# A change to a kernel

A Trainium2 kernel in raw Bass. Each change is traced through the code before it is run; then its result is given, and at the end why.

## The inputs

From the reference program:

~~~python
kernel_name = 'mk_gnn_preln_d4_gnn_r8_8488b8'
~~~

The reference program's inputs, by name, type and shape:

~~~text
x: float32 [6250, 128]
src: int32 [106250]
dst: int32 [106250]
edge_type_8: int32 [106250]
L0_gnn_Wl1: float32 [128, 128]
L0_gnn_bl1: float32 [128]
L0_gnn_Wr1: float32 [128, 128]
L0_gnn_gamma: float32 [128]
L0_gnn_beta: float32 [128]
L0_gnn_Wl2: float32 [128, 128]
L0_gnn_bl2: float32 [128]
L0_gnn_Wr2: float32 [128, 128]
L1_gnn_bases: float32 [2, 4, 128, 128]
L1_gnn_comp: float32 [2, 9, 4]
L1_gnn_root: float32 [2, 128, 128]
L1_gnn_bias: float32 [2, 128]
L2_gnn_W1: float32 [128, 128]
L2_gnn_b1: float32 [128]
L2_gnn_W2: float32 [128, 128]
L2_gnn_b2: float32 [128]
L2_gnn_gamma: float32 [128]
L2_gnn_beta: float32 [128]
L3_gnn_node_anchor: float32 [5, 128]
L3_gnn_attn_w: float32 [5, 128]
L3_gnn_attn_b: float32 [5]
L3_gnn_edge_anchor: float32 [5, 128]
L3_gnn_edge_w: float32 [5, 256]
L3_gnn_edge_b: float32 [5]
~~~

## The kernel

This version passes the check below. Parts that the changes do not touch are left out, as marked.

~~~python
import concourse.bass as bass
from concourse import mybir
from concourse.alu_op_type import AluOpType as ALU
from contextlib import ExitStack
FP = mybir.dt.float32
I32 = mybir.dt.int32
BF = mybir.dt.bfloat16
U8 = mybir.dt.uint8
U16 = mybir.dt.uint16
F8 = mybir.dt.float8e4
ACT = mybir.ActivationFunctionType
AX = mybir.AxisListType
P = 128
N = 6250
E = 106250
NB = 50
# ... lines 17 to 20 left out
COLS = CHUNKS * P
GT = 4
# ... lines 23 to 32 left out
R = 8
A5 = 5
PARTS = 3
B5 = PARTS * A5
D5 = 16
HALO = 48
# ... lines 39 to 42 left out
DENSE = 13
# ... lines 44 to 53 left out
UB = 5
UW = UB * 2 * A5
def gnn_stack(nc, x, src, dst, edge_type, Wl1, bl1, Wr1, gamma0, beta0, Wl2, bl2, Wr2,
# ... lines 57 to 59 left out
    with ctx:
        def sb(name, cols, dt=FP, parts=P):
            return ctx.enter_context(nc.sbuf_tensor(name, [parts, cols], dt))
        def sem(name):
            return ctx.enter_context(nc.semaphore(name))
# ... lines 65 to 71 left out
        dst_rows = dram("dst_rows", [COLS * P], I32)
        adj = dram("adj", [TRASH + (1 << 17), 1], U8)
        X = sb("X", NB * P)
        HA = sb("HA", 2 * NB * P)
        H, A = HA[:, 0:NB * P], HA[:, NB * P:2 * NB * P]
        O = sb("O", NB * P)
        HT = sb("HT", SRCS * PARTS * P // 2)
        T, tail = HT[:, 0:NB * P], HT[:, NB * P:]
        blocks = lambda t: t[:, 0:NB * P].rearrange("p (b f) -> p b f", f=P)
        by_feature = lambda t: t[:, 0:NB * P].rearrange("p (b f) -> p f b", f=P)
        X3, H3, O3, T3 = blocks(X), blocks(H), blocks(O), blocks(T)
        A3 = blocks(A)
        Hs = HT[:, :].bitcast(BF)
        Hs4 = Hs.rearrange("p (b t f) -> p b t f", t=PARTS, f=P)
        adj_tile = [A[:, 0:SRCS * P].bitcast(F8), H[:, 0:SRCS * P].bitcast(F8)]
        adj_zero = O[:, SRCS * P:NB * P]
# ... lines 88 to 116 left out
        G = [GS[:, g * GT * P:(g + 1) * GT * P] for g in range(4)]
        G3 = [t.rearrange("p (j f) -> p j f", f=P) for t in G]
        S = GS[:, 4 * GT * P:]
        S3 = [S[:, i * GT * 2 * P:(i + 1) * GT * 2 * P].rearrange("p (j d) -> p j d", d=2 * P) for i in range(2)]
        S_pair = [S[:, i * 2 * GT * WINDOW:(i + 1) * 2 * GT * WINDOW].rearrange("p (j d) -> p j d", d=WINDOW) for i in range(2)]
        dst_b = [tail[:, i * GT * P:(i + 1) * GT * P].bitcast(I32) for i in range(2)]
# ... lines 123 to 127 left out
        iota = sb("iota", 2 * P)
# ... lines 129 to 148 left out
        in_st, tT = (G[0], G[1]), (G[2], G[3])
        stat = sb("stat", NB)
        stat2 = sb("stat2", NB)
# ... lines 152 to 155 left out
        ext_i = [O[:, a * CHUNKS * EXT:(a + 1) * CHUNKS * EXT].bitcast(I32) for a in range(3)]
        ext3 = [e.rearrange("t (c j) -> t c j", j=EXT) for e in ext_i]
        by_chunk = lambda t: t.rearrange("t (c j) -> t c j", j=EXT)
        cell_key = by_chunk(O[:, 3 * CHUNKS * EXT:3 * CHUNKS * EXT + CHUNKS * EXT // 2].bitcast(U16))
# ... lines 160 to 170 left out
        w_raw = A[:, 0:5 * P].rearrange("p (w f) -> p w f", f=P)
        root_s = A[:, 640:640 + 2 * P].rearrange("p (l o) -> p l o", l=2)
        diag = A[:, 896:896 + 14 * P].rearrange("p (c t) -> p c t", t=P)
        mix = A[:, 2688:2688 + (R + 1) * P].rearrange("p (r f) -> p r f", f=P)
        blk_t = A[:, 3840:3840 + COLS].bitcast(I32)
        blk_f = A[:, 3840 + COLS:3840 + 2 * COLS]
        tile_lo, tile_hi = A[:, 5632:5640], A[:, 5640:5648]
        dst_i, bits_i, mask_i = (H[:, a * COLS:(a + 1) * COLS].bitcast(I32) for a in range(3))
        tmp_i, tmp_f = H[:, 3 * COLS:4 * COLS].bitcast(I32), H[:, 4 * COLS:5 * COLS]
        flag1 = H[:, 5 * COLS:5 * COLS + 16]
        hi_pair = H[:, 5 * COLS + 16:5 * COLS + 16 + COLS // (2 * GT)]
        block_i = H[:, 5 * COLS + 144:5 * COLS + 144 + COLS // GT].bitcast(I32)
# ... lines 183 to 187 left out
        xw_out = [T[:, i * R * P:(i + 1) * R * P] for i in range(4)]
        rest_relation = G[1][:, 0:GT * R].rearrange("p (j r) -> p j r", r=R)
        rest_sel = G[1][:, GT * R:2 * GT * R].rearrange("p (j r) -> p j r", r=R)
        L16 = 4 * GT
        S_l3 = T[:, 0:L16 * P].bitcast(BF).rearrange("p (j d) -> p j d", d=2 * P)
        PRo = T[:, 4096:4096 + NB * 15].rearrange("p (b a) -> p b a", a=15)
        PT = T[:, 4900:4900 + NB * R].rearrange("p (b a) -> p b a", a=R)
# ... lines 195 to 201 stand in the diff
        Qp3 = Qp.rearrange("p (b a) -> p b a", a=B5)
        Q = A[:, 5260:5260 + NB * A5]
        Q3 = Q.rearrange("p (b a) -> p b a", a=A5)
        of_tiles = lambda at, a: A[:, at:at + L16 * a].rearrange("p (j a) -> p j a", a=a)
        p_rows = [of_tiles(5520 + i * L16 * R, R) for i in range(2)]
        z5, y5, d5 = (of_tiles(5800 + i * L16 * A5, A5) for i in (0, 1, 3))
        m5 = A[:, 6120:6120 + L16]
        r5 = A[:, 6136:6136 + L16]
        b5p = A[:, 6152:6152 + L16 * B5 // 2].bitcast(BF).rearrange("p (j a) -> p j a", a=B5)
        products_p = tail[:, 1152:1152 + LOOKED * 245].rearrange("p (j a d) -> p j a d", d=49, a=A5)
        Pp = tail[:, 1888:1888 + NB * B5 // 2].bitcast(BF)
        Pp_part = [Pp[:, t * NB * A5:(t + 1) * NB * A5] for t in range(PARTS)]
        src_rows = tail[:, 2264:2264 + LOOKED * P // 2].bitcast(BF)
        hi_p = tail[:, 2456:2456 + LOOKED * 49].rearrange("p (j d) -> p j d", d=49)
        iota_b = tail[:, 2604:2604 + P].bitcast(BF)
        n5 = [T[:, 5300 + i * NB * A5:5300 + (i + 1) * NB * A5].rearrange("p (b a) -> p b a", a=A5) for i in range(3)]
        zeros = Wcat[0][:, 0:4 * P]
        anchors = Wcat[1][0:UW, 0:UB * P]
        psum = ctx.enter_context(nc.psum_tensor("psum", [P, 8 * 512], FP))
        bank = [psum[:, i * 512:(i + 1) * 512] for i in range(8)]
        by_dst = psum[:, 0:2 * 512]
        b5 = bank[3][:, 0:L16 * A5].rearrange("p (j a) -> p j a", a=A5)
        looked_p = [bank[7][:, 0:245], bank[7][:, 245:490], bank[6][:, 0:245]]
        iota49 = bank[3][:, L16 * A5:L16 * A5 + 49]
# ... lines 226 to 257 left out
        h_ready = sem("h_ready")
# ... lines 259 to 267 left out
        multiplied_d = sem("multiplied_d")
# ... lines 269 to 278 left out
        anchors_clear = sem("anchors_clear")
# ... lines 280 to 302 left out
        dst_in = [sem(f"dst_in{i}") for i in range(2)]
        oht_abs = sem("oht_abs")
# ... lines 305 to 310 left out
        evac_d = sem("evac_d")
# ... lines 312 to 323 left out
        soft_in = sem("soft_in")
        soft_exp = sem("soft_exp")
        soft_mul = sem("soft_mul")
        lo_abs = sem("lo_abs")
        lo_ready = sem("lo_ready")
        ready5 = sem("ready5")
        parts5 = sem("parts5")
# ... lines 331 to 336 stand in the diff
        rest_staged = sem("rest_staged")
        rest_gathered = [sem(f"rest_gathered{z}") for z in range(7)]
        rest_step = [sem(f"rest_step{z}") for z in range(7)]
        rest_windows = sem("rest_windows")
        rest_summed = sem("rest_summed")
        rest_added = sem("rest_added")
        rest_counted = sem("rest_counted")
# ... lines 344 to 350 left out
        HOP1, PROJ, ANCHOR = range(3)
        BY_DVE, BY_ACT = (PROJ,), (HOP1, ANCHOR)
        TO_SAGE1, TO_SAGE2, TO_GIN = range(3)
        blocks_in = lambda i: {PROJ: 2, ANCHOR: UB}.get(i, 1)
        steps_of = lambda i: NB // blocks_in(i)
        steps_before = lambda i, of=range(3): sum(steps_of(l) for l in of if l < i)
# ... lines 357 to 361 left out
        def in_pairs(eng, body):
            body(0, 0, 0)
            body(1, 1, 0)
            with eng.Fori(1, DENSE // 2) as it:
# ... lines 366 to 368 left out
        def in_fours(eng, body, steps):
# ... lines 370 to 372 left out
            with eng.Fori(1, rounds + 1) as it:
# ... lines 374 to 377 left out
        def turn_before(turn, lag):
            return (turn[0], turn[1] - lag) if turn[1] >= lag else (turn[0] - 1, turn[1] - lag + 4)
        def is_block(b, *these):
            return isinstance(b, int) and b in these
        class Chain:
            def __init__(self, eng, sem):
                self.eng, self.sem, self.n = eng, sem, 0
            def __call__(self, ins):
                self.n += 1
                ins.then_inc(self.sem, 1)
# ... lines 388 to 395 left out
        def _(sp):
# ... lines 397 to 408 left out
            def clear_adjacency(first, last, done):
                for g in range(first, last):
                    group = adj[g << 22:(g + 1) << 22, :].rearrange("(p c) o -> p (c o)", p=P)[:, 0:SRCS * GW]
                    sp.dma_start(group.rearrange("p (a c) -> p a c", c=GW),
                                 adj_zero.bitcast(U8).unsqueeze(1).broadcast_to([P, SRCS, GW])).then_inc(done, 16)
# ... lines 414 to 426 left out
            sp.dma_start(X3[:, 0:48, :], x[0:48 * P, :].rearrange("(b p) f -> p b f", p=P)).then_inc(x_in, 16)
            sp.dma_start(X3[0:LAST, 48, :], x[48 * P:N, :]).then_inc(x_in, 16)
# ... lines 429 to 433 left out
            loads += [(root_s, root.rearrange("l i o -> i l o")),
                      (comp_b[:, :], comp.rearrange("l r n -> (l r n)").partition_broadcast(P)),
                      (W1s[:, :], W1), (W2s[:, :], W2)]
            loads += [(row, v.partition_broadcast(P)) for row, v in (
# ... lines 438 to 447 left out
            sp.dma_start(dst_rows.rearrange("(c t p) -> t c p", p=P, c=CHUNKS), ext3[1][:, :, HALO:HALO + P]).then_inc(dst_out, 16)
            def load_adjacency(q, groups):
                for g in groups:
# ... lines 451 to 454 left out
                    if q == TO_GIN and g == 0:
                        sp.wait_ge(combined, 2 * HOP_BLOCKS)
                    if g == 1:
                        sp.wait_ge(split_done, 5 * (q + 1))
                        sp.wait_ge(table_in, (48, 80, 128)[q])
                    elif q * DENSE + g > 1:
                        sp.wait_ge(multiplied_d, q * DENSE + g - (1 if g else 0))
                    tile = adj_tile[g % 2].bitcast(U8)
                    group = adj[g << 22:(g + 1) << 22, :].rearrange("(p c) o -> p (c o)", p=P)
# ... lines 464 to 470 stand in the diff
                        sp.wait_ge(oht_abs, k + 1)
                        sp.dma_start(dst_b[s][:, :], dst_rows[bass.ds(edge, GT * P)].partition_broadcast(P)).then_inc(dst_in[s], 16)
            def store_h(first, last):
                in_table = h_table.rearrange("(b p) f -> p b f", p=P)
                sp.dma_start(in_table[:, first:last, :], H3[:, first:last, :]).then_inc(table_in, 16)
            def store_normed(v, norm, first):
                sp.wait_ge(h_first, first)
                store_h(0, NORM_DVE // 2)
                sp.wait_ge(h_ready, v)
# ... lines 480 to 487 left out
            sp.wait_ge(h_ready, 2)
# ... lines 489 to 497 left out
            def store_first(b, node, place):
                sp.wait_ge(evac_d, steps_before(HOP1) + b + 3)
# ... lines 500 to 502 left out
            with sp.Fori(0, NB // 4) as it:
# ... lines 504 to 508 left out
            sp.dma_start(xw_rows(1, HOP_BLOCKS * P), xw_out[(NB - 1) % 4].rearrange("p (r f) -> p r f", f=P)).then_inc(pads_stored, 16)
            with sp.Fori(0, HOP_BLOCKS) as b:
                sp.wait_ge(hop_evac_d, b + 2)
                sp.sem_inc(sp_turn, 1)
                sp.wait_ge(hop_evac_a, b + 2)
                sp.dma_start(xw_rows(1, sp.snap(b * P, min_val=0, max_val=(HOP_BLOCKS - 1) * P)),
                             xw_out[0].rearrange("p (r f) -> p r f", f=P)).then_inc(hop_stored, 16)
# ... lines 516 to 521 stand in the diff
            for j in range(UB):
                for i, anchor in enumerate((node_anchor, edge_anchor)):
                    row = (2 * j + i) * A5
                    sp.dma_start(anchors[row:row + A5, j * P:(j + 1) * P], anchor).then_inc(anchors_in, 16)
            group_destinations(GROUPS + 4)
            with if_rest(sp):
                sp.wait_ge(rest_table, 2)
                sp.dma_start(q_table.rearrange("(b p) a -> p b a", p=P), Q3).then_inc(rest_table_in, 16)
            sp.wait_ge(evac_d, steps_before(ANCHOR) + steps_of(ANCHOR) // 2 + 2)
            sp.dma_start(out[0:NB // 2 * P, :].rearrange("(b p) f -> p b f", p=P), X3[:, 0:NB // 2, :]).then_inc(stored, 16)
            sp.wait_ge(evac_d, steps_before(ANCHOR) + steps_of(ANCHOR) + 2)
            sp.dma_start(out[NB // 2 * P:48 * P, :].rearrange("(b p) f -> p b f", p=P), X3[:, NB // 2:48, :]).then_inc(stored, 16)
            sp.dma_start(out[48 * P:N, :], X3[0:LAST, 48, :]).then_inc(stored, 16)
            sp.wait_ge(stored, 48)
        @block.gpsimd
        def _(pool):
            nc.gpsimd.iota(iota[:, :], [[1, 2 * P]], base=0, channel_multiplier=0,
                           allow_small_or_imprecise_dtypes=True).then_inc(consts, 1)
            nc.gpsimd.iota(iota_p[:, :], [[0, 1]], base=0, channel_multiplier=1,
                           allow_small_or_imprecise_dtypes=True).then_inc(consts, 1)
            nc.gpsimd.iota(trash_i, [[1, COLS]], base=0, channel_multiplier=1 << 10,
                           allow_small_or_imprecise_dtypes=True).then_inc(consts, 1)
            def gather(to, table, idx, done):
                nc.gpsimd.indirect_dma_start(out=to, out_offset=None, in_=table,
                                             in_offset=bass.IndirectOffsetOnAxis(ap=idx, axis=0)).then_inc(done, 16)
            def gather_pass(l, table):
                with pool.Fori(0, ITERS // 2) as i2:
# ... lines 549 to 582 left out
            def gather_rest(z, *tables):
                with if_rest(pool):
# ... lines 585 to 588 left out
                    with pool.Fori(0, GROUPS) as k:
# ... lines 590 to 610 left out
            nc.gpsimd.memset(O[:, :], 0.0).then_inc(rest_cleared, 1)
            gather_rest(REST_GIN, (h_table, P))
            pool.wait_ge(table_in, 144)
            with pool.Fori(0, ITERS // 2) as i2:
                for u in range(2):
# ... lines 616 to 619 left out
                    for t in range(LOOKED, L16):
# ... lines 621 to 623 left out
        def _(act):
            def sqrt(to, of, v):
                act.wait_ge(to_root, v)
                nc.scalar.activation(to, of, ACT.Sqrt).then_inc(rooted, 1)
            def stage_columns(l, it, u):
                if not is_block(it, 0, 1):
                    act.wait_ge(windows_summed, GROUPS * l + it * 4)
                nc.scalar.activation(stage16[u][:, :], xw_i[:, bass.ds(it * L16, L16)], ACT.Copy).then_inc(idx_staged, 1)
            def evacuate_next(b):
# ... lines 633 to 635 left out
                nc.scalar.activation(A[:, bass.ds(b * P, P)], bank[4][:, 0:P], ACT.Identity,
                                     bias=hop_bias[:, 1:2]).then_inc(hop_evac_a, 1)
            def stage_pass(l):
# ... lines 639 to 646 left out
                with act.Fori((LAG + 1) // 2, ITERS // 2 - 1) as i2:
# ... lines 648 to 654 left out
            def one_hot_rows(it, g, to, used, used_at, meanwhile=None):
                k = it * 4 + g
                act.wait_ge(dst_in[g % 2], 16 * (it * 2 + g // 2 + 1))
                act.wait_ge(used, used_at)
                nc.scalar.activation(to[0], dst_b[g % 2][:, :], ACT.Abs, bias=neg_row[0][:, bass.ds(k, 1)])
                nc.scalar.activation(to[1], dst_b[g % 2][:, :], ACT.Abs, bias=neg_row[1][:, bass.ds(k, 1)]).then_inc(oht_abs, 1)
                if meanwhile:
                    meanwhile()
                act.wait_ge(oht_abs, k + 3)
                nc.scalar.activation(to[0], to[0], ACT.Relu, bias=1.0, scale=-1.0)
                nc.scalar.activation(to[1], to[1], ACT.Relu, bias=1.0, scale=-1.0).then_inc(oht_ready, 1)
            def block_loop(i, stage_block=None, late=None):
                w = width_in(i)
                parts = UW if i == ANCHOR else P
                steps = steps_of(i)
                def body(b, s, turn):
                    n = steps_before(i) + b
                    if stage_block and is_block(b, 0):
                        act.wait_ge(transposed, n + 2)
                        for first in range(2):
                            stage_block(first, first).then_inc(staged_a, 1)
                    act.wait_ge(transposed, n + 3)
                    act.wait_ge(multiplied, n + 1)
                    if i == HOP1:
                        act.wait_ge(evac_d, n + 1)
                    nc.scalar.activation(tT[s][0:parts, 0:w], bank[6 + s][0:parts, 0:w], ACT.Copy).then_inc(t_copied, 1)
                    if stage_block and not is_block(b, steps - 2, steps - 1):
                        stage_block(b + 2, s).then_inc(staged_a, 1)
                    if late and not is_block(b, 0):
                        late(b - 1, 1 - s, turn_before(turn, 1))
                in_fours(act, body, steps)
                if late:
                    late(steps - 1, (steps - 1) % 2, ((steps - 1) // 4, (steps - 1) % 4))
            def normalise(norm):
                act.wait_ge(scales_ready, norm)
                with act.Fori(0, NORM_ACT_STEPS) as it:
                    for j in range(5):
                        b = it * 5 + NORM_DVE + j
                        last = nc.scalar.activation(H[:, bass.ds(b * P, P)], X[:, bass.ds(b * P, P)], ACT.Relu,
                                                    bias=neg_mean[:, bass.ds(b, 1)], scale=stat2[:, bass.ds(b, 1)])
                    last.then_inc(h_act, 1)
            def stage_h(b, s):
                return nc.scalar.activation(in_st[s][:, 0:P], H[:, bass.ds(b * P, P)], ACT.Copy)
            def split(q):
                def middle(c):
                    act.wait_ge(split_rest, 5 * q + c + 1)
                    at = slice(c * 10, min(SRCS, c * 10 + 10))
                    nc.scalar.activation(Hs4[:, at, 1, :], halves_of[c % 2][:, 0:at.stop - at.start, :], ACT.Copy).then_inc(split_mid, 1)
                for c in range(5):
                    at = slice(c * 10, min(SRCS, c * 10 + 10))
                    nc.scalar.activation(Hs4[:, at, 0, :], H3[:, at, :], ACT.Copy).then_inc(split_high, 1)
                    if c:
                        middle(c - 1)
                middle(4)
            def turn_own(q, roots):
                def norm(g):
                    at = bass.ds(g * 4, blocks_of(g))
                    act.wait_ge(to_root, g + roots + 1)
                    nc.scalar.activation(stat2[:, at], stat[:, at], ACT.Sqrt).then_inc(rooted, 1)
                def body(g, s, pair):
                    w = blocks_of(g) * P
                    act.wait_ge(multiplied_d, q * DENSE + g + 1)
# ... lines 717 to 728 left out
            act.sem_inc(oht_abs, 2)
# ... lines 730 to 739 left out
            sqrt(stat2[:, :], stat[:, :], 1)
            normalise(1)
            act.wait_ge(prep_done, 1)
            act.wait_ge(h_act, NORM_ACT_STEPS)
            act.wait_ge(h_ready, 1)
            split(TO_SAGE1)
            turn_own(TO_SAGE1, 1)
            sqrt(sd[:, :], var[:, :], DENSE + 2)
            act.wait_ge(h_ready, 2)
            split(TO_SAGE2)
            turn_own(TO_SAGE2, DENSE + 2)
            sqrt(stat2[:, :], stat[:, :], 2 * DENSE + 3)
            normalise(2)
            def evacuate(m, s, turn):
                act.wait_ge(multiplied, steps_before(HOP1) + m + 3)
                to = xw_out[turn[1]]
                if not is_block(turn[0], 0):
                    act.wait_ge(xw_stored[turn[1]], 16 * turn[0])
                nc.scalar.activation(to[:, 4 * P:8 * P], bank[3 + 2 * s][:, :], ACT.Copy).then_inc(evac_a, 1)
            act.wait_ge(h_ready, 3)
            act.wait_ge(h_act, NORM_ACT_STEPS * 2)
            block_loop(HOP1, stage_h, evacuate)
            stage_pass(0)
            stage_pass(1)
            sqrt(stat2[:, :], stat[:, :], 2 * DENSE + 4)
            normalise(3)
            act.wait_ge(h_ready, 4)
            act.wait_ge(h_act, NORM_ACT_STEPS * 3)
# ... lines 768 to 779 stand in the diff
            def rows_ahead(it, u, g):
                lo = lo_l3[u][:, g * GT:(g + 1) * GT, :]
                def source_distances():
                    act.wait_ge(scattered, 4 if isinstance(it, int) else it * 4 + g - 3)
                    for j in range(GT):
                        last = nc.scalar.activation(lo[:, j, :], iota[:, 0:P], ACT.Abs,
                                                    bias=neg_lo[:, bass.ds(it * L16 + g * GT + j, 1)])
                    last.then_inc(lo_abs, 1)
                one_hot_rows(it, g, [oht_l3[:, g, h, :] for h in range(2)], q_looked, it * 4 + g + 1,
                             source_distances if g < 2 else None)
                if g < 2:
                    act.wait_ge(lo_abs, it * 2 + g + 1)
                    nc.scalar.activation(lo, lo, ACT.Relu, bias=1.0, scale=-1.0).then_inc(lo_ready, 1)
# ... lines 793 to 804 stand in the diff
                    rows_ahead(it + 1, 1 - u, 0)
                    act.wait_ge(soft_in, it + 2)
                    nc.scalar.activation(y5, z5, ACT.Exp).then_inc(soft_exp, 1)
                    stage_16(it + 2, u)
                    rows_ahead(it + 1, 1 - u, 1)
                    copy_sources(it + 1)
                    for g in range(2, 4):
                        rows_ahead(it + 1, 1 - u, g)
            with if_rest(act):
                with act.Fori(0, GROUPS) as k:
                    act.wait_ge(rest_soft, k + 1)
                    nc.scalar.activation(y5[:, 0:GT, :], z5[:, 0:GT, :], ACT.Exp).then_inc(rest_exp, 1)
            act.wait_ge(u_ready, 1)
            block_loop(ANCHOR, lambda b, s: nc.scalar.activation(in_st[s][:, 0:UW], U[:, bass.ds(b * UW, UW)], ACT.Copy))
        @block.tensor
        def _(pe):
# ... lines 821 to 826 left out
            def count_same(n, first, last, width, ahead, behind, first_step):
                for k in range(1, n + 1):
                    pe.wait_ge(same_ready, first_step + k)
                    e = same[k % 2]
                    for i, lo in enumerate(range(first, last, 4)):
# ... lines 832 to 835 left out
                        done = nc.tensor.matmul(bank[behind + i][:, 0:cols], ident_b[:, :], e[:, lo - first:hi - first, HALO - k:HALO - k + P],
                                                start=(k == 1 and ahead != behind), stop=(k == n))
                    done.then_inc(same_used, 1)
# ... lines 839 to 880 left out
            def first_blocks(k, groups):
                return nc.values_load_multi_w_load_instructions(
                    blk_i[0:1, bass.ds(k, groups)], engines=[mybir.EngineType.PE], min_val=0, max_val=NB - 2)[1]
# ... lines 884 to 896 left out
            def sum_pass(l, of_block):
# ... lines 898 to 912 left out
                with pe.Fori(0, LAG) as it:
                    iteration(it, None)
                with pe.Fori(LAG, ITERS) as it:
# ... lines 916 to 918 left out
            def rest_pass(z):
                with if_rest(pe):
                    if z == REST_SAGE1:
                        pe.sem_inc(dense_steps, 5 * DENSE)
                    with pe.Fori(0, GROUPS) as k:
                        pe.wait_ge(rest_gathered[z], 16 * GT * (k + 1))
                        pe.sem_inc(pe_turn, 1)
                        with pe.Fori(0, WINDOWS) as w:
# ... lines 927 to 937 left out
            def multiply(q, between, after=None):
                def body(g, s, pair):
# ... lines 940 to 957 left out
                    if q != TO_GIN:
# ... lines 959 to 973 left out
                    last.then_inc(multiplied_d, 1)
# ... lines 975 to 989 left out
            def gin():
                def hidden(g, s):
                    w = blocks_of(g) * P
                    pe.wait_ge(agg_copied, TO_GIN * DENSE + g + 2)
                    pe.wait_ge(hidden_a, g)
                    nc.tensor.matmul(bank[4][:, 0:w], W1s[:, :], agg_s[s][:, 0:w], start=True, stop=True).then_inc(hidden_d, 1)
                def products(g, s):
                    pe.wait_ge(hidden_a, g + 1)
                    pe.wait_ge(products_d, TO_GIN * DENSE + g)
# ... lines 999 to 1002 left out
                multiply(TO_GIN, {12: hidden, 30: products})
            def block_loop(i, products, first=None):
                w = width_in(i)
                lag = 2 if first else 1
                def body(b, s, turn):
                    n = steps_before(i) + b
                    if i in BY_DVE:
                        pe.wait_ge(staged_d, steps_before(i, BY_DVE) + b + 1)
                    if i in BY_ACT:
                        pe.wait_ge(staged_a, steps_before(i, BY_ACT) + b + 1)
                    pe.wait_ge(t_copied, n + 1)
                    for c in range(0, w, P):
                        last = nc.tensor.transpose(bank[6 + s][:, c:c + P], in_st[s][:, c:c + P], ident[:, :])
                    last.then_inc(transposed, 1)
                    if first and not is_block(b, 0):
                        early(b - 1, 1 - s)
                    if not is_block(b, *range(lag)):
                        product(b - lag, (s + lag) % 2)
                def early(m, s):
                    pe.wait_ge(t_copied, steps_before(i) + m + 3)
                    first(m, s)
                def product(m, s):
                    if not first:
                        pe.wait_ge(t_copied, steps_before(i) + m + 3)
                    pe.wait_ge(evac_d, steps_before(i) + m + 1)
                    products(m, s).then_inc(multiplied, 1)
                in_fours(pe, body, steps_of(i))
                if first:
                    early(steps_of(i) - 1, (steps_of(i) - 1) % 2)
                for m in range(steps_of(i) - lag, steps_of(i)):
                    product(m, m % 2)
# ... lines 1034 to 1050 left out
            block_loop(HOP1, first_products)
# ... lines 1052 to 1063 left out
            block_loop(PROJ, project)
# ... lines 1065 to 1074 left out
            def by_source(u, t):
                return nc.tensor.matmul(bank[2][:, 0:245], lo_l3[u][:, t, :], M_l3[:, t, :],
# ... lines 1077 to 1082 left out
            def add_zeros(start):
                for i, cols in enumerate((4 * P, 4 * P, 245)):
                    last = nc.tensor.matmul(bank[i][:, 0:cols], ident[:, :], zeros[:, 0:cols],
                                            start=start, stop=not start, skip_group_check=True)
                return last
            def turn_sources(it, u):
                pe.wait_ge(lo_ready, it * 2 + 1)
                for j in range(LOOKED):
                    last = nc.tensor.transpose(bank[6][:, j * P:(j + 1) * P], lo_l3[u][:, j, :], ident[:, :])
                last.then_inc(src_turned, 1)
            def look_up_sources(it):
                pe.wait_ge(src_copied, it + 1)
                for j in range(LOOKED):
                    for t in range(PARTS):
                        last = nc.tensor.matmul(looked_p[j], src_rows[:, j * P:(j + 1) * P], Pp_part[t].rearrange("p (a b) -> p a b", a=A5)[:, :, 0:49],
# ... lines 1098 to 1108 stand in the diff
                    it = i2 * 2 + u
                    first = first_blocks(it * 4 + 4, 1)
                    pe.wait_ge(logits_done, it + 2)
                    look_up_logits(it + 1, 1 - u, first)(0)
                    pe.wait_ge(p_taken, it + 1)
                    turn_sources(it + 1, 1 - u)
# ... lines 1115 to 1132 left out
            with if_rest(pe):
                with pe.Fori(0, GROUPS) as k:
# ... lines 1135 to 1137 left out
                    with pe.Fori(0, WINDOWS) as w:
# ... lines 1139 to 1143 left out
            def anchor_sums(m, s):
                nc.tensor.matmul(bank[2 + 2 * s][:, 0:3 * P], tT[s][0:UW, 0:P], anchors[:, 0:3 * P], start=True, stop=True)
                return nc.tensor.matmul(bank[3 + 2 * s][:, 0:(UB - 3) * P], tT[s][0:UW, 0:P], anchors[:, 3 * P:UB * P], start=True, stop=True)
            pe.wait_ge(anchors_in, 16 * 2 * UB)
            block_loop(ANCHOR, anchor_sums)
        @block.vector
        def _(dve):
# ... lines 1151 to 1157 left out
            def root(ins):
                roots[0] += 1
                ins.then_inc(to_root, 1)
                dve.wait_ge(rooted, roots[0])
            def node_sum(ins):
                sums[0] += 1
                ins.then_inc(to_sum, 1)
# ... lines 1165 to 1167 left out
            dve.sem_inc(evac_d, 2)
# ... lines 1169 to 1180 left out
            V.memset(X3[:, 48:NB, :], 0.0).then_inc(cleared, 1)
# ... lines 1182 to 1184 left out
            ch(V.tensor_scalar(ident[:, :], iota[:, 0:P], iota_p[:, :], None, ALU.is_equal))
# ... lines 1186 to 1238 left out
            for half, (lo, hi) in enumerate(((P, 5 * P), (5 * P, COLS))):
                ch(V.tensor_copy(repeat[:, lo:hi], bank[2 + half][:, 0:hi - lo]))
                ins = V.scalar_tensor_tensor(repeat[:, lo:hi], repeat[:, lo:hi], float(P), bank[half][:, 0:hi - lo], ALU.mult, ALU.add)
                ch(ins) if half == 0 else ins.then_inc(repeats_ready, 1)
# ... lines 1243 to 1245 left out
            ch(V.tensor_reduce(tile_lo[:, 0:CHUNKS], raw_f3[1], AX.X, ALU.min))
            ch(V.tensor_reduce(tile_hi[:, 0:CHUNKS], raw_f3[1], AX.X, ALU.max))
# ... lines 1248 to 1252 left out
            def all_row_stats(of):
                with dve.Fori(0, NB // 10) as it:
# ... lines 1255 to 1260 left out
            def layer_norm(taken=0):
                normed[0] += 1
                if taken == 0:
                    all_row_stats(X)
# ... lines 1265 to 1273 left out
                V.tensor_scalar(stat[:, :], total[:, :], 1.0 / NCHANNELS, EPS, ALU.mult, ALU.add).then_inc(to_root, 1)
# ... lines 1275 to 1277 left out
                ch(V.tensor_tensor(H3[:, mine, :], X3[:, mine, :], of_block(mean, mine), ALU.subtract))
                dve.wait_ge(rooted, roots[0])
                ch(V.reciprocal(stat2[:, :], stat2[:, :]))
                V.scalar_tensor_tensor(neg_mean[:, :], mean[:, :], -1.0, stat2[:, :], ALU.mult, ALU.mult).then_inc(scales_ready, 1)
                for at, ready in ((slice(0, NORM_DVE // 2), h_first), (slice(NORM_DVE // 2, NORM_DVE), h_ready)):
                    V.scalar_tensor_tensor(H3[:, at, :], H3[:, at, :], 0.0, of_block(stat2, at), ALU.max, ALU.mult).then_inc(ready, 1)
            def wait_for_normed(v):
                dve.wait_ge(h_ready, v)
# ... lines 1286 to 1352 left out
            class Steps:
                def __init__(self, sem, k, steps, done=0, more=0):
                    self.sem, self.at, self.n, self.steps = sem, k * steps + done, 0, steps + more
                def __call__(self, ins):
                    self.n += 1
                    assert self.n <= self.steps
                    ins.then_inc(self.sem, 1)
# ... lines 1360 to 1414 left out
            def split(of, rest, parts, then):
                split_into(of, rest, [parts[:, :, t * A5:(t + 1) * A5] for t in range(PARTS)], then)
            def split_into(of, rest, parts, then):
                then(V.tensor_copy(parts[0], of))
                then(V.tensor_tensor(rest, of, parts[0], ALU.subtract))
                then(V.tensor_copy(parts[1], rest))
                then(V.tensor_tensor(rest, rest, parts[1], ALU.subtract))
                then(V.tensor_copy(parts[2], rest))
# ... lines 1423 to 1456 left out
            def block_loop(i, evacuate, stage_block=None, lag=1):
                def body(b, s, turn):
                    if stage_block and is_block(b, 0):
                        dve.wait_ge(transposed, steps_before(i) + 2)
                        stage_block(b, s).then_inc(staged_d, 1)
                    if stage_block and not is_block(b, steps_of(i) - 1):
                        dve.wait_ge(transposed, steps_before(i) + b + 2)
                        stage_block(b + 1, 1 - s).then_inc(staged_d, 1)
                    if not is_block(b, *range(lag)):
                        out_of_psum(b - lag, (s + lag) % 2, turn_before(turn, lag))
                def out_of_psum(m, s, turn):
                    dve.wait_ge(multiplied, steps_before(i) + m + 3)
                    evacuate(m, s, turn).then_inc(evac_d, 1)
                in_fours(dve, body, steps_of(i))
                for m in range(steps_of(i) - lag, steps_of(i)):
                    out_of_psum(m, m % 2, (m // 4, m % 4))
                dve.wait_ge(evac_d, steps_before(i) + steps_of(i) + 2)
# ... lines 1474 to 1495 left out
            def sage(q, bias):
# ... lines 1497 to 1520 left out
                def squared_norm(then, g):
# ... lines 1522 to 1531 left out
                    V.scalar_tensor_tensor(stat[:, at], mean[:, at], P / 2.0, total[:, at], ALU.mult, ALU.add).then_inc(to_root, 1)
                def scaled(then, g):
# ... lines 1534 to 1543 left out
                    if q == TO_SAGE2:
# ... lines 1545 to 1549 left out
                        statistics(X, g).then_inc(row_stats_in, 1)
                def body(g, s, pair):
                    n = q * DENSE + g
                    nb = blocks_of(g)
                    dve.wait_ge(multiplied_d, n + 1)
# ... lines 1555 to 1581 left out
            def gin():
                def body(g, s, pair):
                    n = TO_GIN * DENSE + g
                    w = blocks_of(g) * P
                    dve.wait_ge(multiplied_d, n + 1)
# ... lines 1587 to 1593 left out
                def deviate(g):
                    dve.wait_ge(products_d, g + (TO_GIN * DENSE + 1))
                    return deviations(Steps(norm_step, g, 2, SAGE_STEPS, 1), g)
                def add_bias(g):
                    nb = blocks_of(g)
                    dve.wait_ge(multiplied_w, TO_GIN * DENSE + g + 1)
# ... lines 1600 to 1605 left out
            def edge_columns():
                dve.wait_ge(ranges_b, 1)
                for i, (to, op) in enumerate(((lo_g, ALU.min), (hi_g, ALU.max))):
                    for half, cols in enumerate((4 * P, 3 * P)):
                        ch(V.tensor_reduce(to[:, half * P:half * P + cols // GT],
                                           bank[4 + 2 * i + half][:, 0:cols].rearrange("p (g j) -> p g j", j=GT), AX.X, op))
                of_pair = lambda t: t.rearrange("p (g j) -> p g j", j=2)
                ch(V.tensor_reduce(lo_pair[:, :], of_pair(lo_g[:, :]), AX.X, ALU.min))
                ch(V.tensor_reduce(hi_pair, of_pair(hi_g[:, :]), AX.X, ALU.max))
# ... lines 1615 to 1633 left out
            def needs_rest():
                top = lambda i, of: ch(V.reduce_max(flag1[:, i:i + 1], of, AX.X))
# ... lines 1636 to 1640 left out
                ch(V.tensor_tensor(of_group, of_group, iota[:, 0:GROUPS], ALU.is_le))
                top(1, of_group)
                for i, (groups, most) in enumerate(((8, 4), (16, 8), (48, 20))):
                    ch(V.tensor_scalar(of_group[:, 0:groups], hi_g[:, 0:groups], float(most), None, ALU.is_ge))
                    top(2 + i, of_group[:, 0:groups])
# ... lines 1646 to 1664 left out
                V.reduce_max(rest_f[:, :], flag1[:, 0:10], AX.X).then_inc(flagged, 1)
# ... lines 1666 to 1674 left out
                V.memset(stat[:, :], 0.0).then_inc(prep_done, 1)
# ... lines 1676 to 1706 left out
            V.memset(O[:, :], 0.0).then_inc(prep_over, 1)
# ... lines 1708 to 1713 left out
            ch(V.reduce_sum(rest_deg[:, :], counts[:, :].rearrange("p (b r) -> p b r", r=R), AX.X))
# ... lines 1715 to 1718 left out
            for at, ready in zip(halves, (h_first, h_ready)):
                ch(V.tensor_tensor(T3[:, at, :], O3[:, at, :], over_half(sd[:, :]), ALU.mult))
                V.tensor_tensor(H3[:, at, :], T3[:, at, :], over_half(mu[:, :]), ALU.add).then_inc(ready, 1)
            dve.wait_ge(h_ready, 2)
            split_h(TO_SAGE2)
            ch(V.memset(O[:, :], 0.0))
# ... lines 1725 to 1732 left out
            def evacuate(m, s, turn):
                if not is_block(turn[0], 0):
                    dve.wait_ge(xw_stored[turn[1]], 16 * turn[0])
                V.tensor_copy(xw_out[turn[1]][:, 0:4 * P], bank[2 + 2 * s][:, :])
                V.tensor_scalar(at_block(A, m), bank[s][:, 0:P], hop_bias[:, 0:1], None, ALU.add)
                return V.tensor_copy(at_block(O, m), tT[s][:, 0:P])
            def combine_first(b):
                dve.wait_ge(hop_evac_d, b + 1)
                V.scalar_tensor_tensor(hop_sum[:, :], at_block(A, b), 0.0, at_block(O, b), ALU.max, ALU.add).then_inc(combined, 1)
            def evacuate_next(b):
# ... lines 1743 to 1745 left out
                V.tensor_copy(at_block(O, b), hop_sum[:, :]).then_inc(hop_evac_d, 1)
            def combine_second(b):
                V.scalar_tensor_tensor(hop_sum[:, :], at_block(O, b), 0.5, at_block(A, b), ALU.mult, ALU.add).then_inc(combined, 1)
            def add_turned(b):
                dve.wait_ge(hop_turned, b + 1)
                V.scalar_tensor_tensor(at_block(X, b), bank[6][:, 0:P], 0.5, at_block(X, b), ALU.mult, ALU.add).then_inc(hop_added, 1)
                dve.wait_ge(hop_added, b + 2)
                dve.sem_inc(dve_turn, 1)
                V.bn_stats(row_stats[:, bass.ds(b * 6, 6)], at_block(X, b)).then_inc(row_stats_in, 1)
# ... lines 1755 to 1757 left out
            block_loop(HOP1, evacuate)
# ... lines 1759 to 1766 left out
            split_h(TO_GIN)
            dve.wait_ge(rest_cleared, 1)
            rest_pass(REST_GIN, src_i)
            ch(V.tensor_tensor(X3, X3, by_feat(BE2), ALU.add))
            gin()
            batch_norm(GA2, lambda half: V.tensor_tensor(T3[:, halves[half], :], O3[:, halves[half], :], over_half(mu[:, :]), ALU.subtract))
            for at in halves:
# ... lines 1774 to 1801 stand in the diff
            def take_sources(it, u):
                dve.wait_ge(p_looked, it + 1)
                chosen = hi_p.unsqueeze(2).broadcast_to([P, LOOKED, A5, 49])
                V.tensor_tensor(products_p[:, 0:2], bank[7][:, 0:490].rearrange("p (j a d) -> p j a d", d=49, a=A5), chosen[:, 0:2], ALU.mult)
                V.tensor_tensor(products_p[:, 2], bank[6][:, 0:245].rearrange("p (a d) -> p a d", a=A5), chosen[:, 2],
                                ALU.mult).then_inc(p_taken, 1)
                dve.wait_ge(p_taken, it + 1)
                return V.reduce_sum(p_rows[u][:, 0:LOOKED, 0:A5], products_p, AX.X)
# ... lines 1810 to 1812 left out
            with dve.Fori(0, ITERS // 2) as i2:
                for u in range(2):
                    it = i2 * 2 + u
                    step = [0]
                    def then(ins, meanwhile=None):
                        step[0] += 1
                        ins.then_inc(soft_step, 1)
# ... lines 1820 to 1822 left out
                    def columns(g):
                        dve.wait_ge(scattered_d, it * 4 + g + 1)
                        for t in range(g * GT, (g + 1) * GT):
                            V.tensor_scalar(S_l3[:, t, :], iota_b, dl[:, bass.ds(it * L16 + t, 1)], None, ALU.is_equal)
                    def source_rows(g):
                        for t in range(g * GT, (g + 1) * GT):
                            V.tensor_scalar(lo_l3[u][:, t, :], iota[:, 0:P], neg_lo[:, bass.ds(it * L16 + t, 1)], 0.0,
                                            ALU.add, ALU.is_equal)
                    def block_columns():
                        dve.wait_ge(parts5, it + 1)
                        V.tensor_tensor(hi_l3, iota49.unsqueeze(1).broadcast_to([P, L16, 49]),
                                        over(src_hi[:, bass.ds(it * L16, L16)], L16, 49), ALU.is_equal)
# ... lines 1835 to 1840 left out
                    dve.wait_ge(gathered16[u], 16 * (L16 - LOOKED) * (i2 + 1))
                    dve.wait_ge(q_looked, it * 4 + 4 + 4)
                    then(V.reduce_sum(z5, bank[4 + u][:, 0:L16 * B5].rearrange("p (j t a) -> p j a t", t=PARTS, a=A5), AX.X),
# ... lines 1844 to 1848 left out
                    then(V.reduce_max(m5, z5, AX.X))
                    V.tensor_tensor(z5, z5, over(m5, L16, A5), ALU.subtract).then_inc(soft_in, 1)
# ... lines 1851 to 1853 left out
                    dve.wait_ge(soft_exp, it + 2)
                    then(V.reduce_sum(r5, y5, AX.X), lambda: columns(3))
                    then(V.reciprocal(r5, r5))
                    V.tensor_tensor(b5, y5, over(r5, L16, A5), ALU.mult).then_inc(soft_mul, 1)
                    dve.wait_ge(soft_mul, it + 1)
                    groups = iter(range(4))
                    def interleaved(ins):
                        g = next(groups, None)
                        if g is None:
                            ins.then_inc(parts5, 1)
                        else:
                            then(ins, lambda: by_block_and_anchor(g))
                    split(b5, d5, b5p, interleaved)
# ... lines 1867 to 1872 left out
            for first, last in ((0, 32), (32, 49)):
                ch(V.reduce_sum(n5[1][:, first:last, :], in_parts[:, first:last], AX.X))
            ch(V.tensor_tensor(n5[1][:, 0:49, :], n5[1][:, 0:49, :], bank[2][:, 0:245].rearrange("p (b a) -> p b a", a=A5), ALU.add))
            V.tensor_scalar(U3[:, 0:49, A5:2 * A5], n5[1][:, 0:49, :], 0.5, None, ALU.mult).then_inc(u_ready, 1)
            def add_anchors(m, s, turn):
                for to, sums in ((X[:, bass.ds(m * UB * P, 3 * P)], bank[2 + 2 * s][:, 0:3 * P]),
                                 (X[:, bass.ds(m * UB * P + 3 * P, (UB - 3) * P)], bank[3 + 2 * s][:, 0:(UB - 3) * P])):
                    last = V.tensor_tensor(to, to, sums, ALU.add)
                return last
            block_loop(ANCHOR, add_anchors)
# ... lines 1883 to 1901 left out
~~~

## The check

Each version is built for the chip and then run in the instruction-level simulator with its race detector on. The run must end, and the outputs must be finite and agree with the reference within bounds. A version can fail by a data race, a semaphore race, a deadlock, NaN or inf, wrong values, a read of memory that it has not written, or a refusal by the build. The simulator fills memory that was never written with NaN and refuses most reads of bytes that still belong to an earlier tile. The race detector takes semaphore waits and drains, with what follows from them, as order. Queue order serves between TensorE's matmuls and transposes, except in the row-tile case below; on another engine it does not order a compute instruction's write after an earlier compute instruction's read, whatever the distance. It also counts as data races, when nothing orders them, two engines on one PSUM bank and 32-partition quadrant, reads included; two matmuls from different row tiles of one tiling mode into one bank and quadrant; and two Pool instructions in which different Q7 cores both read or both write the same 16 partitions, the cores being counted from each operand's start partition. A wait on an engine's compute instruction covers its earlier compute instructions. Most reads of SBUF or PSUM bytes last written under another tensor's name are refused, padding included.

## Change 1, to the kernel above

~~~diff
--- before.py
+++ after.py
@@ -195,7 +195,7 @@
         U = S[:, 0:NB * 2 * A5]
         U3 = U[:, :].rearrange("p (b a) -> p b a", a=2 * A5)
         M_l3 = O[:, 0:L16 * 245].rearrange("p (j m) -> p j m", m=245)
-        lo_l3 = [t.rearrange("p (j d) -> p j d", d=P) for t in (O[:, 3920:3920 + L16 * P], A[:, 2048:2048 + L16 * P])]
+        lo_l3 = [t.rearrange("p (j d) -> p j d", d=P) for t in (A[:, 2048:2048 + L16 * P], O[:, 3920:3920 + L16 * P])]
         oht_l3 = A[:, 0:2048].bitcast(BF).rearrange("p (g h e) -> p g h e", g=4, h=2)
         hi_l3 = A[:, 4096:4096 + L16 * 49].rearrange("p (j d) -> p j d", d=49)
         Qp = A[:, 4880:4880 + NB * B5 // 2].bitcast(BF)
@@ -331,6 +331,7 @@
         scattered = sem("scattered")
         scattered_d = sem("scattered_d")
         zeros_done = sem("zeros_done")
+        q_split = sem("q_split")
         scat_all = sem("scat_all")
         rest_table = sem("rest_table")
         rest_table_in = sem("rest_table_in")
@@ -464,7 +465,7 @@
                     for h, (a, b) in enumerate(((0, 25 * GW), (25 * GW, SRCS * GW))):
                         sp.dma_start(tile[:, a:b], group[:, a:b]).then_inc(adj_in[g % 2][h], 16)
             def group_destinations(groups):
-                with sp.Fori(0, groups // 2) as it:
+                with sp.Fori(GT // 2, groups // 2) as it:
                     for s in range(2):
                         k = it * 2 + s
                         edge = sp.snap(k * (GT * P), min_val=0, max_val=(groups - 1) * GT * P)
@@ -516,6 +517,10 @@
             load_adjacency(TO_GIN, range(1))
             store_normed(4, 3, 4)
             load_adjacency(TO_GIN, range(1, DENSE))
+            sp.wait_ge(multiplied_d, (TO_GIN + 1) * DENSE)
+            for k in range(GT):
+                sp.wait_ge(oht_abs, k + 1)
+                sp.dma_start(dst_b[k % 2][:, :], dst_rows[k * GT * P:(k + 1) * GT * P].partition_broadcast(P)).then_inc(dst_in[k % 2], 16)
             sp.wait_ge(p_ready, 1)
             sp.dma_start(p_table.rearrange("(b p) a -> p b a", p=P), PT).then_inc(table_in, 16)
             sp.wait_ge(anchors_clear, 1)
@@ -768,12 +773,6 @@
             split(TO_GIN)
             relu_hidden()
             sqrt(sd[:, :], var[:, :], 2 * DENSE + 5)
-            sqrt(stat2[:, :], stat[:, :], 2 * DENSE + 6)
-            normalise(4)
-            act.wait_ge(h_ready, 5)
-            block_loop(PROJ)
-            act.wait_ge(soft_in, 1)
-            nc.scalar.activation(n5[0], n5[0], ACT.Exp).then_inc(soft_exp, 1)
             def stage_16(it, u):
                 act.wait_ge(logits_done, it + 1)
                 nc.scalar.activation(stage16[u][:, :], src_i[:, bass.ds(it * L16, L16)], ACT.Copy).then_inc(idx16, 1)
@@ -793,12 +792,18 @@
             def copy_sources(it):
                 act.wait_ge(src_turned, it + 1)
                 nc.scalar.activation(src_rows, bank[6][:, 0:LOOKED * P], ACT.Copy).then_inc(src_copied, 1)
+            act.wait_ge(multiplied_d, (TO_GIN + 1) * DENSE)
+            for g in range(4):
+                rows_ahead(0, 0, g)
+            sqrt(stat2[:, :], stat[:, :], 2 * DENSE + 6)
+            normalise(4)
             stage_16(0, 0)
             stage_16(1, 1)
-            act.wait_ge(zeros_done, 1)
-            for g in range(4):
-                rows_ahead(0, 0, g)
+            act.wait_ge(h_ready, 5)
+            block_loop(PROJ)
             copy_sources(0)
+            act.wait_ge(soft_in, 1)
+            nc.scalar.activation(n5[0], n5[0], ACT.Exp).then_inc(soft_exp, 1)
             with act.Fori(0, ITERS // 2) as i2:
                 for u in range(2):
                     it = i2 * 2 + u
@@ -1098,11 +1103,14 @@
                                                 start=(t == 0), stop=(t == PARTS - 1))
                 last.then_inc(p_looked, 1)
             pe.wait_ge(zeros_done, 1)
+            turn_sources(0, 0)
+            pe.wait_ge(evac_d, steps_before(PROJ) + steps_of(PROJ) + 2)
             add_zeros(True)
+            pe.wait_ge(q_split, 1)
             lookup = look_up_logits(0, 0, first_blocks(0, 4))
             for g in range(4):
                 lookup(g)
-            turn_sources(0, 0)
+            pe.wait_ge(q_split, 2)
             look_up_sources(0)
             with pe.Fori(0, ITERS // 2) as i2:
                 for u in range(2):
@@ -1774,28 +1782,37 @@
                 ch(V.tensor_tensor(T3[:, at, :], T3[:, at, :], over_half(sd[:, :]), ALU.mult))
             ch(V.tensor_tensor(X3, X3, T3, ALU.add))
             layer_norm()
+            V.memset(PT, 0.0)
+            V.tensor_copy(iota_b, iota[:, :])
+            V.memset(U[:, :], 0.0)
+            V.tensor_copy(iota49, iota[:, 0:49])
+            V.memset(anchors, 0.0).then_inc(anchors_clear, 1)
+            V.memset(zeros, 0.0).then_inc(zeros_done, 1)
+            dve.wait_ge(zeros_done, 1)
             wait_for_normed(5)
-            block_loop(PROJ, lambda m, s, turn: V.tensor_copy(T[:, bass.ds(m * 30 + 4096, 30)], bank[2 + s][:, 0:30]),
-                       lambda b, s: V.tensor_copy(in_st[s][:, 0:2 * P], H[:, bass.ds(b * 2 * P, 2 * P)]))
             anchors_of = lambda t: t.unsqueeze(1).broadcast_to([P, NB, A5])
-            ch(V.memset(PT, 0.0))
+            def project_out(m, s, turn):
+                V.tensor_tensor(X[:, bass.ds(m * 2 * P, 2 * P)], X[:, bass.ds(m * 2 * P, 2 * P)], H[:, bass.ds(m * 2 * P, 2 * P)], ALU.add)
+                return V.tensor_copy(T[:, bass.ds(m * 30 + 4096, 30)], bank[2 + s][:, 0:30])
+            block_loop(PROJ, project_out, lambda b, s: V.tensor_copy(in_st[s][:, 0:2 * P], H[:, bass.ds(b * 2 * P, 2 * P)]))
             V.tensor_copy(PT[:, :, 0:A5], PRo[:, :, A5:2 * A5]).then_inc(p_ready, 1)
             ch(V.tensor_tensor(Q3, PRo[:, :, 2 * A5:3 * A5], anchors_of(ab[:, A5:]), ALU.add))
-            split(Q3, n5[2], Qp3, ch)
-            split_into(PRo[:, :, A5:2 * A5], n5[2], [t.rearrange("p (a b) -> p b a", a=A5) for t in Pp_part], ch)
-            ch(V.tensor_copy(iota_b, iota[:, :]))
-            ch(V.memset(U[:, :], 0.0))
-            ch(V.tensor_copy(iota49, iota[:, 0:49]))
-            V.memset(zeros, 0.0).then_inc(zeros_done, 1)
+            def counted(sem):
+                def split_step(ins):
+                    done[0] += 1
+                    ch(ins) if done[0] % 5 else ins.then_inc(sem, 1)
+                return split_step
+            done = [0]
+            split(Q3, n5[2], Qp3, counted(q_split))
             ch(V.tensor_tensor(n5[0], PRo[:, :, 0:A5], anchors_of(ab[:, 0:A5]), ALU.add))
             ch(V.reduce_max(stat[:, :], n5[0], AX.X))
             V.tensor_tensor(n5[0], n5[0], over(stat[:, :], NB, A5), ALU.subtract).then_inc(soft_in, 1)
+            dve.wait_ge(q_split, 1)
+            split_into(PRo[:, :, A5:2 * A5], n5[2], [t.rearrange("p (a b) -> p b a", a=A5) for t in Pp_part], counted(q_split))
             dve.wait_ge(soft_exp, 1)
             ch(V.reduce_sum(stat[:, :], n5[0], AX.X))
             ch(V.reciprocal(stat2[:, :], stat[:, :]))
             ch(V.tensor_tensor(U3[:, :, 0:A5], n5[0], over(stat2[:, :], NB, A5), ALU.mult))
-            V.memset(anchors, 0.0).then_inc(anchors_clear, 1)
-            ch(V.tensor_tensor(X3, X3, H3, ALU.add))
             def source_blocks(it):
                 return V.tensor_tensor(hi_p, iota49.unsqueeze(1).broadcast_to([P, LOOKED, 49]),
                                        over(src_hi[:, bass.ds(it * L16, LOOKED)], LOOKED, 49), ALU.is_equal)
~~~

### Trace

1. Hunks in order.
- `lo_l3`: slot 0 moves to A[2048:4096], slot 1 to O[3920:5968].
- New semaphore `q_split`.
- `group_destinations` starts at it=2. Four destination loads (k=0..3) move ahead of the `p_ready` wait, behind `multiplied_d >= 39`.
- ACT: `rows_ahead(0,0,g)` now precedes the last layer-norm root. `stage_16(0/1)` precedes PROJ, and the n5 Exp follows `copy_sources(0)`. ACT's `zeros_done` wait is gone.
- PE: `turn_sources(0,0)` comes first, then a new `evac_d` wait, `add_zeros`, `q_split` 1, the lookups, `q_split` 2.
- DVE: the memsets of PT, U, anchors and zeros and the copies to `iota_b` and `iota49` precede PROJ. X+H is folded into the PROJ evacuation, and the splits count on `q_split`.

2. Does swapped `lo_l3` overlap a neighbour? In A: oht 0:2048, lo 2048:4096, hi_l3 4096:4880, Qp 4880:5255, Q 5260:5510, p_rows from 5520. In O: M_l3 is 0:3920, then lo 3920:5968, below 6400. Both slots have 2048 columns, and all printed users index `lo_l3[u]`. There is no overlap.

3. Is A free when ACT first writes it? `adj_tile[0]` is A, and GIN group 12 uses it. PE attaches `last.then_inc(multiplied_d, 1)` at each group, so 3*13=39 is the final one. ACT waits `(TO_GIN + 1) * DENSE` = 39. The load of group 12 was ordered before those matmuls. Batch-norm lines that are printed touch O, T and X, not A. O was still live there, which explains the swap. Slot 1 in O is first written inside the ACT loop, after `h_ready` 5 and `soft_in`, which follow DVE's last use of O3.

4. Are `dst_b` bytes free? They are tail[0:1024] inside HT, read as Hs4 by the dense matmuls. SP waits for 39 too. T3 is HT[0:6400], disjoint. Lines 123 to 127 are left out and could put something else in tail; nothing printed collides.

5. Destination counts. `oht_abs` begins at 2. k=0 waits 1 and k=1 waits 2: both pass. k=2 waits 3, after the Abs pair of group 0, the last reader of dst_b[0]. k=3 waits 4, after group 1. ACT waits dst_in[0] 16, dst_in[1] 16, then 32, 32. The loop resumes at it=2, k=4, waiting 5, after group 2. Its last k is groups-1. The sequence is the same as one unbroken loop.

6. Can ACT block before the root? `rows_ahead(0,0,g)` needs `q_looked >= g+1`. DVE's `it * 4 + 4 + 4` implies an initial 4. `scattered >= 4` for integer `it`, against `it*4+g-3` later, also implies an initial 4. `stage_16` waits `logits_done` 1 and 2; PE's `it + 2` fits an initial 2. Where those initial increments stand is in left-out lines. If one stood after PROJ on PE or DVE, ACT would hang. `evac_d` and `oht_abs` get theirs at the head of their engine programs, but the others' place is unseen. This stays a residual risk. SP's loads depend only on 39 and ACT.

7. Root order: DVE's `layer_norm` sends `to_root` and waits `rooted`. ACT runs sd's root (31), the rows, then stat2's root (32). The order of roots is unchanged.

8. DVE's early writes. PT is T[4900:5300]; the last T3 read is the `ch`-waited X3 add. iota_b is tail[2604:2732], within 3008. U is in S, past G[0..3], so it does not overlap in_st or tT. zeros and anchors are in Wcat; `project`'s operand is left out, though its output is 30 columns wide. `zeros_done` is waited on the same engine, covering the earlier ones. PT's later copy and U3's later writes are therefore ordered.

9. Does PROJ destroy `iota49`? It sits in bank[3][80:129]; PROJ writes bank[2+s][:,0:30]. A start matmul clears bits over the whole bank, not data, as the Trainium skill's PSUM page says, so DVE still reads the values. As to a collision: PE's first bank 3 product follows `staged_d`, incremented by DVE after the copy, so the access is ordered.

10. `project_out`: m=0 covers X[0:256], m=12 covers 3072:3328, m=24 covers 6144:6400. All 50 blocks are added once. H is read only by DVE at this stage. ACT's normalise reads of X must be over: `wait_for_normed(5)` waits `h_ready`, and its further lines are left out, but staging H blocks already required ACT's half. The add precedes the copy that increments `evac_d`, so the final `evac_d` wait orders it before `add_anchors`. H and X are SBUF, both legal.

11. PE after PROJ: the last product waits t_copied before+24+3, the final copy, so banks 6 and 7 are drained of ACT reads. `turn_sources(0,0)` writes bank 6 with `lo_ready` 1. `add_zeros` writes bank 2, which DVE reads for m=24 (s=0). Could these collide? The new wait of `steps_of(PROJ) + 2` requires m=24's evacuation, so no. Bank 3's evacuation comes earlier.

12. `q_split`: each split makes five calls. Calls 1-4 use `ch`, the 5th raises it to 1; calls 6-9 use `ch`, the 10th raises it to 2. `done` is bound before any call. The second split rewrites n5[2], read by the first's fifth call; `dve.wait_ge(q_split, 1)` orders that. PE reads Qp after 1 and Pp after 2.

13. Cycle check: ACT copies sources after PE's turning, which needs only `zeros_done` and `lo_ready`. It then does Exp after `soft_in`. DVE reaches `soft_in` without PE or ACT, then finishes the Pp split before waiting `soft_exp`. PE's `q_split` 2 is thus reached. `look_up_sources(0)` overwrites bank 6 only after `src_copied`. SP stores PT after `p_ready`, then loads anchors after `anchors_clear`, already set. No cycle shows.

14. Weighing: no printed line gives a fault. The riskiest new access is `add_zeros(True)` into bank 2 against DVE's last PROJ read, closed by the added `evac_d` wait. Next is the early write to A, closed by `multiplied_d` 39. The remaining doubt lies in the unseen initial increments and aliases of tail. The forecast is a pass.

Verdict before the run: it passes the check (chance of passing: 80 in 100).

### Result

The version passed the check. It also gave the right result on a Trainium2 chip.

## Why change 1 passed

A near version failed with a data race:

~~~text
PsumBankConflict: PSUM bank conflict (core 0): DVE READ(psum) and the earlier PE WRITE(psum) both use PSUM bank 2, partitions 0-31, and nothing orders them: the earlier instruction is PE instruction #11530 and engine DVE is only synchronized with PE instructions through #11524.
Prior Instruction I-11123 :  PE Matmult out=[dt.float32@psum_set+1024:[[4096, 128], [1, 245]]] in=[dt.float32@Wcat0_set:[[1152, 128], [1, 245]], dt.float32@ident_set:[[128, 128], [1, 128]]] start_tensor_calc=True stop_tensor_calc=False tile_size=(128, 128) tile_position=(0, 0) 
[cut]
~~~

From that version to this one:

~~~diff
--- before.py
+++ after.py
@@ -1105,4 +1105,5 @@
             pe.wait_ge(zeros_done, 1)
             turn_sources(0, 0)
+            pe.wait_ge(evac_d, steps_before(PROJ) + steps_of(PROJ) + 2)
             add_zeros(True)
             pe.wait_ge(q_split, 1)
~~~

The easiest place to break was bank 2, between the end of PROJ and the lookups. `project_out` for m=24 (s=0) reads `bank[2 + s][:, 0:30]`, and `add_zeros(True)` writes banks 0, 1 and 2.

The last product waits only for `evac_d` at `steps_before(PROJ) + 25`. With the initial 2, that covers evacuations 0 to 22. Nothing earlier on PE orders m=24's read, because this change raises `zeros_done` before the PROJ loop. In the starting kernel `zeros_done` followed that loop and its final `evac_d` wait, so it protected the bank.

Here `pe.wait_ge(evac_d, steps_before(PROJ) + steps_of(PROJ) + 2)` requires all 25 evacuations before `add_zeros`. The near version lacks exactly this line. The printed prior instruction is a matmul at psum+1024 with 245 columns, with inputs `Wcat0_set` and `ident_set` and start True: the third matmul of `add_zeros(True)`. The DVE side is named only as a read of bank 2, likely m=24's copy.

The rule is in the message and the check's text: two engines on one bank and quadrant need an order. The PSUM page of the Trainium skill says such a meeting raises a hardware error on trn2. The near version on a chip: not run.

The trace in hindsight. The forecast was right, and step 11 decided it: it found the bank 2 pair and the wait that orders it. Step 13 is false in "DVE reaches `soft_in` without PE or ACT": the PROJ loop before it waits on `transposed` and `multiplied` from PE, and PE waits on ACT's `t_copied`. Only the stretch after the loop is free of both, and the conclusion of no cycle stands. Steps 4, 6, 8, 9 and 10 leaned on left-out lines: aliases of `tail`, the place of the initial increments, the operand of `project`, earlier users of bank 3, and the rest of `wait_for_normed`. The pass settles these for the check, and the chip run gave the right result.

To carry over. When a semaphore's increment moves ahead of a loop, list every PSUM read in that loop which its old position ordered before a later matmul. Check that a wait covering the last evacuation now stands before the first matmul into that bank.
